# A change to a kernel

A Trainium2 kernel in raw Bass. Each change is traced through the code before it is run; then its result is given, and at the end why.

## The inputs

From the reference program:

~~~python
kernel_name = 'mk_sandwich_d1_jaxref_r4_061a62'
~~~

The reference program's inputs, by name, type and shape:

~~~text
L0_attn_hidden_states: float32 [2, 1024, 512]
L0_attn_w_qkv: float32 [512, 1536]
L0_attn_b_qkv: float32 [1536]
L0_attn_w_proj: float32 [512, 512]
L0_attn_b_proj: float32 [512]
L0_ffn_gate_w: float32 [8, 512]
L0_ffn_w1: float32 [8, 352, 512]
L0_ffn_w2: float32 [8, 512, 352]
L0_ffn_w3: float32 [8, 352, 512]
L0_ffn_sw1: float32 [352, 512]
L0_ffn_sw2: float32 [512, 352]
L0_ffn_sw3: float32 [352, 512]
L0_ffn_expert_bias: float32 [8]
~~~

## The kernel

This version passes the check below. Parts that the changes do not touch are left out, as marked.

~~~python
import math
from contextlib import ExitStack
import numpy as np
import concourse.bass as bass
from concourse import mybir
F32 = mybir.dt.float32
F32R = mybir.dt.float32r
BF16 = mybir.dt.bfloat16
U32 = mybir.dt.uint32
ALU = mybir.AluOpType
ACT = mybir.ActivationFunctionType
P = 128
B, S, D = 2, 1024, 512
HEADS, HD = 16, 32
GROUPS = HEADS // 4
STEPS = B * GROUPS
DC = D // P
CH = 512
HALVES = S // CH
CHUNKS = B * HALVES
TT = CH // P
QT = S // P
HID = 352
MT = 3
MROWS = [128, 128, HID - 256]
E = 8
EPS = 1e-5
MASKED = -1e30
QMID = 256
def slopes():
    start = 2.0 ** (-2.0 ** (-(math.log2(HEADS) - 3)))
    return np.array([start * start ** i for i in range(HEADS)], np.float32)
def constants():
# ... lines 34 to 39 left out
    return {
        "rel": rel,
        "pos": np.concatenate([pos_key, pos_query], 1),
        "slopes": np.broadcast_to(slopes().reshape(GROUPS, 1, 4), (GROUPS, P, 4)).copy(),
        "ident": np.eye(P, dtype=np.float32),
        "future": np.where(k > q, np.float32(MASKED), np.float32(0)),
# ... lines 46 to 48 left out
    def __init__(self, sem, per_turn):
        self.sem, self.per_turn, self.n, self.base = sem, per_turn, 0, 0
    def turn(self, index):
        assert self.n in (0, self.per_turn), self.n
        self.base, self.n = index * self.per_turn, 0
    def start(self, base):
        self.base, self.n = base, 0
    def post(self, ins):
        ins.then_inc(self.sem, 1)
        self.n += 1
    @property
    def count(self):
        return self.base + self.n
    def link(self, eng, ins):
        self.post(ins)
        eng.wait_ge(self.sem, self.count)
SCORE_UNITS = [(pair, qc, j) for pair in range(2) for qc in range(2) for j in range(4 * qc + 4)]
MAX_UNITS = [(h, i) for h in range(4) for k in range(QT // 2) for i in (QT - 1 - k, k)]
NS, NM = len(SCORE_UNITS), len(MAX_UNITS)
MAX_END = 0.79
def spread_maxima():
    work = [min(CH, CH * (qc + 1) - P * j) for _, qc, j in SCORE_UNITS]
    cost = [P * (i + 1) + P for _, i in MAX_UNITS]
    done, at, u = 0, [], 0
    for v in range(NS):
        share = sum(cost) * min(1, sum(work[:v + 1]) / (MAX_END * sum(work)))
        first = u
        while u < NM and done + cost[u] / 2 <= share:
            done, u = done + cost[u], u + 1
        at.append(range(first, u))
    assert u == NM
    return at
MAX_FROM = 12 - NM // DC
def max_in_a(g, d):
    n = (g - MAX_FROM) * DC + d
    return [n] if n >= 0 else []
def max_bank(u):
    return 2 * (u % 2)
def score_bank(v, e):
    return 3 + (2 * v + e) % 3
MAX_AT = spread_maxima()
PROJ_AT = [5, 7, 8, 10]
ROOTS_AT = [15, 20]
SPLIT_AT = 21
MAX_BY = 1 + max(v for v in range(NS) if MAX_AT[v])
def group_of(v):
    pair, qc, _ = SCORE_UNITS[v]
    return 2 * pair + qc
GROUP_LAST = [max(v for v in range(NS) if group_of(v) == g) for g in range(4)]
GROUP_END = {v: group_of(v) for v in range(NS) if v == NS - 1 or group_of(v + 1) != group_of(v)}
FIRST = [("tr", 0), ("tr", 1), ("gate",), ("logits",)]
LAST_BODY = [("hidden", -1, 0), ("route",), ("hidden", -1, 1), ("scores",), ("hidden", -1, 2),
# ... lines 101 to 107 left out
BODY = list(LAST_BODY)
# ... lines 109 to 117 left out
TENANTS = ("tr", "gate", "logits", "hidden", "scores", "spread", "proj")
class Turns:
    def __init__(self, plan, units_before, k=0):
        self.plan, self.before = plan, units_before
        self.units = [u for u in plan if u[0] in TENANTS]
        assert len(self.units) % 2 == 0
    def slot(self, u):
        return self.units.index(u) % 2
    def bank(self, u):
        return 4 + 2 * self.slot(u)
    def used(self, u):
        return self.before + self.units.index(u) + 1
    def freed(self, u):
        return self.half(self.before) + self.units.index(u) // 2 + 1
    def half(self, n):
        return n // 2 if isinstance(n, int) else self.halved
    def with_half(self, halved):
        self.halved = halved
        return self
def units_in(plan):
    return len([u for u in plan if u[0] in TENANTS])
PRO_UNITS, BODY_UNITS = units_in(FIRST), units_in(BODY)
def first_turns():
    return Turns(FIRST, 0)
def body_turns(c, last):
    turns = Turns(LAST_BODY if last else BODY, PRO_UNITS + c * BODY_UNITS)
    return turns.with_half(PRO_UNITS // 2 + c * (BODY_UNITS // 2))
A_CHAIN = 3
NORM_AT = 3
C_CHAIN_FIRST = 6
C_CHAIN_PROLOGUE = 7
C_CHAIN_ROUTE = 6
C_CHAIN_FINAL = 3
def build(nc, x_in, wqkv, bqk, bv, wp, bp, gate, w1, w3, w2, sw1, sw3, sw2, eb,
          rel, pos, slp_in, ident_in, future_in, iota_in, out):
    ctx = ExitStack()
    with ctx:
        def sem(name):
            return ctx.enter_context(nc.semaphore(name))
        def place(stack, name, shape, dt):
            return stack.enter_context(nc.sbuf_tensor(name, shape, dt))
        qk_d = nc.dram_tensor("qk_split", (STEPS, 2, 2, P, S), F32, kind="Internal").ap()
        v_d = nc.dram_tensor("v_rows", (CHUNKS, CH, D), F32, kind="Internal").ap()
        att_d = nc.dram_tensor("attended", (CHUNKS, GROUPS, P, CH), F32, kind="Internal").ap()
        x1_d = nc.dram_tensor("after_attention", (CHUNKS, P, TT, D), F32, kind="Internal").ap()
        rec_d = nc.dram_tensor("one_over_sums", (STEPS, 4, S), F32, kind="Internal").ap()
# ... lines 164 to 168 left out
        pos_b = place(ctx, "pos_b", [P, 16], F32)
        slp = [place(ctx, f"slp{n}", [P, 4], F32) for n in range(2)]
        key_bias = [place(ctx, f"key_bias{n}", [P, 4, 8], F32) for n in range(2)]
        rowmax = place(ctx, "rowmax", [P, 4, QT], F32)
# ... lines 173 to 191 left out
        with ExitStack() as a:
# ... lines 193 to 201 left out
            v_st = [v_st0, place(a, "v_st1", [P, QT, P], F32)]
            ones = place(a, "ones", [P, HD], F32)
            probs = place(a, "probs", [P, 3, 2, CH], F32)
            raw = place(a, "raw", [P, 2, HALVES, CH], F32)
# ... lines 206 to 248 left out
        ps = ctx.enter_context(nc.psum_tensor("ps", [P, 8, 512], F32))
# ... lines 250 to 270 left out
        a_xlo = sem("a_xlo")
        a_mm = sem("a_mm")
        a_hi = sem("a_hi")
        a_ev = sem("a_ev")
        qk_stored = [sem(f"qk_stored{n}") for n in range(4)]
        v_stored = [sem(f"v_stored{n}") for n in range(4)]
        b_tab = sem("b_tab")
        b_init = sem("b_init")
        b_rows_init = sem("b_rows_init")
        b_slopes = [sem(f"b_slopes{n}") for n in range(2)]
        b_in = [[sem(f"b_in{n}{pair}") for pair in range(2)] for n in range(2)]
        b_vin = [sem(f"b_vin{n}") for n in range(2)]
        b_alibi = sem("b_alibi")
        b_kbias = sem("b_kbias")
        b_s1 = sem("b_s1")
        b_max = sem("b_max")
# ... lines 287 to 317 left out
        x_free = sem("x_free")
        c_xn = sem("c_xn")
        c_xhi = sem("c_xhi")
        c_xT = sem("c_xT")
        c_first = sem("c_first")
        c_use = sem("c_use")
        c_free = [sem(f"c_free{n}") for n in range(2)]
        c_wsc = sem("c_wsc")
        c_schi = sem("c_schi")
        c_silu = sem("c_silu")
        c_ghi = sem("c_ghi")
        c_glo = sem("c_glo")
        c_down = sem("c_down")
        c_y = sem("c_y")
        c_out = sem("c_out")
        c_stored = sem("c_stored")
        block = ctx.enter_context(nc.Block())
        def wait_alone(eng, sem, value):
            eng.wait_ge(sem, value)
            eng.sem_inc(waited_alone, 1)
        @block.sync
        def _(sp):
            sp.dma_start(ident[:, :], ident_in).then_inc(ident_loaded, 16)
            wq = wqkv.rearrange("(d p) n -> p d n", p=P)
            x_chunks = x_in.rearrange("b (h t p) n -> (b h) p t n", h=HALVES, p=P)
            qk_chunks = qk_d.rearrange("(b g) t l p (h n) -> b h g t p l n", b=B, h=HALVES)
            def store_a(c, last):
                if not last:
                    wait_alone(sp, a_xn, c + 1)
                    sp.dma_start(x_a[:, :, :], x_chunks[c + 1]).then_inc(ax_in, 16)
                for g in range(12):
                    slot = g % 4
                    sp.wait_ge(a_ev, c * 12 + g + 1)
                    if g < 8:
                        sp.dma_start(qk_chunks[c // HALVES, c % HALVES, g % 4, g // 4],
                                     qk_out[:, slot, :, :].bitcast(F32)).then_inc(qk_stored[slot], 16)
                    else:
                        sp.dma_start(v_d[c, slot * P:(slot + 1) * P, :], v_out[:, slot, :]
                                     ).then_inc(v_stored[slot], 16)
            sp.dma_start(x_a[:, :, :], x_chunks[0]).then_inc(ax_in, 16)
            for third in range(3):
                sp.dma_start(wraw_third[third], wq[:, :, third * D:(third + 1) * D]
                             ).then_inc(wraw_in[third], 16)
            sp.dma_start(pos_b[:, :], pos).then_inc(b_tab, 16)
            sp.dma_start(bqk_a[:, :], bqk).then_inc(biases_in, 16)
            sp.dma_start(bv_a[:, :], bv).then_inc(biases_in, 16)
            v_steps = v_d.rearrange("(b c) (j p) (g d) -> b g p (c j) d", b=B, p=P, d=P)
            def load_values(it, par, pair):
                cols = slice(64 * pair, 64 * (pair + 1))
                sp.dma_start(v_st[par][:, :, cols], v_steps[it // GROUPS, it % GROUPS, :, :, cols]
                             ).then_inc(b_vin[par], 16)
            def load_pair(it, par, pair):
                if not (isinstance(it, int) and it < 2):
                    sp.wait_ge(b_pv, (it - 2) * NS + (pair + 1) * NS // 2)
                if pair == 0:
                    sp.dma_start(slp[par][:, :], slp_in[it % GROUPS]).then_inc(b_slopes[par], 16)
                heads = slice(2 * pair, 2 * pair + 2)
                for t, dst, halves in ((0, q_st[par], (0, 1, 0)), (1, k_st[par], (0, 0, 1))):
                    for r, l in enumerate(halves):
                        sp.dma_start(dst[HD * r:HD * (r + 1), heads, :].bitcast(F32),
                                     qk_d[it, t, l, 64 * pair:64 * (pair + 1), :]
                                     .rearrange("(h d) n -> d h n", d=HD)).then_inc(b_in[par][pair], 16)
                if not (isinstance(it, int) and it == 0):
                    load_values(it, par, pair)
            def store_rows(it, par):
                sp.wait_ge(b_shhi, it + 1)
                sp.dma_start(q_st[par][96:97, :, :].bitcast(F32).rearrange("p h (i n) -> p (h i) n", n=P),
                             shift_hi[:, :].bitcast(F32)).then_inc(b_rows, 16)
                sp.wait_ge(b_shlo, it + 1)
                sp.dma_start(q_st[par][97:98, :, :].bitcast(F32).rearrange("p h (i n) -> p (h i) n", n=P),
                             shift_lo[:, :].bitcast(F32)).then_inc(b_rows, 16)
            def store_pair(it, pair):
                sp.wait_ge(b_raw, 4 * it + 2 * pair + 2)
                if pair == 0 and not (isinstance(it, int) and it == 0):
                    sp.wait_ge(b_rec, it)
                for e in range(2):
                    row = 64 * pair + HD * e
                    sp.dma_start(sums[row:row + HD, :],
                                 raw[64 + HD * e:65 + HD * e, pair, :, :]
                                 .rearrange("p c (m n) -> p (c m) n", n=HD)).then_inc(sums_moved, 16)
                sp.dma_start(att_by_step(it)[64 * pair:64 * (pair + 1)], raw[0:64, pair, :, :]
                             ).then_inc(att_stored[pair], 16)
            def store_recips(it):
                sp.wait_ge(b_rec, it + 1)
                sp.dma_start(rec_d[it].rearrange("h (m n) -> (h m) n", n=HD), recips[:, :]
                             ).then_inc(sums_moved, 16)
            def att_by_step(it):
                return att_d.rearrange("(b c) g p n -> b g p c n", c=HALVES)[it // GROUPS, it % GROUPS]
            def sp_step(it, par, more=True, maxima=True, scores=True, invert=True):
                if more:
                    if isinstance(it, int) and it == 0:
                        sp.wait_ge(a_mm, 12 * CHUNKS)
                        load_values(0, 0, 0)
                        load_values(0, 0, 1)
                    load_pair(it + 1, 1 - par, 0)
                if scores:
                    store_pair(it - 1, 0)
                if maxima:
                    store_rows(it, par)
                if more:
                    load_pair(it + 1, 1 - par, 1)
                if scores:
                    store_pair(it - 1, 1)
                if scores and invert:
                    store_recips(it - 1)
            with sp.Fori(0, CHUNKS - 1) as c:
                store_a(c, False)
            sp.wait_ge(w_lo_done, 3)
            sp.wait_ge(a_xn, CHUNKS)
            sp.wait_ge(a_tr, CHUNKS * DC)
            for s in range(4):
                sp.wait_ge(qk_stored[s], 16 * 2 * HALVES)
                sp.wait_ge(v_stored[s], 16 * HALVES)
            sp.dma_start(rel_b[:, :], rel).then_inc(b_tab, 16)
            load_pair(0, 0, 0)
            load_pair(0, 0, 1)
            store_a(CHUNKS - 1, True)
            sp_step(0, 0, scores=False)
            sp_step(1, 1)
            for s in range(4):
                sp.wait_ge(qk_stored[s], 16 * 2 * CHUNKS)
                sp.wait_ge(v_stored[s], 16 * CHUNKS)
            with sp.Fori(1, STEPS // 2 - 1) as n:
                sp_step(2 * n, 0)
                sp_step(2 * n + 1, 1)
            sp_step(STEPS - 2, 0)
            out_chunks = out.rearrange("b (h t p) n -> (b h) p t n", h=HALVES, p=P)
            rec_chunks = rec_d.rearrange("(b g) h (c n) -> b c g h n", b=B, c=HALVES)
            def load_rec(c, r):
                for h in range(4):
                    sp.dma_start(rec_c[HD * h:HD * (h + 1), :, :],
                                 rec_chunks[c // HALVES, c % HALVES, 2 * r:2 * r + 2, h, :]
                                 .partition_broadcast(HD)
                                 ).then_inc(c_rec, 16)
            def load_att(c):
                sp.dma_start(att_c[:, :, :], att_d[c].rearrange("g p n -> p g n")).then_inc(c_att, 16)
            for n in range(2):
                sp.wait_ge(att_stored[n], 16 * GROUPS)
            sp.wait_ge(sums_moved, 16 * 5 * GROUPS)
            load_att(0)
            load_rec(0, 0)
            sp.dma_start(wp_c[:, :, :], wp.rearrange("(d p) n -> p d n", p=P)).then_inc(c_wp, 16)
            sp_step(STEPS - 1, 1, more=False, invert=False)
            sp.wait_ge(c_mul, 2)
            load_rec(0, 1)
            store_recips(STEPS - 2)
            sp.wait_ge(b_pv, (STEPS - 1) * NS)
            sp.wait_ge(b_max, STEPS * NM)
            sp.wait_ge(b_rows, 32 * STEPS)
            sp.dma_start(bp_c[:, :], bp).then_inc(c_wp, 16)
            sp.dma_start(x_c[:, :, :], x_chunks[0]).then_inc(c_x, 16)
            sp.dma_start(xs_raw, sw1.rearrange("(d p) n -> p d n", p=P)).then_inc(c_sraw[0], 16)
            sp.dma_start(gr_raw, sw3.rearrange("(d p) n -> p d n", p=P)).then_inc(c_sraw[1], 16)
            store_pair(STEPS - 1, 0)
            store_pair(STEPS - 1, 1)
            sp.wait_ge(b_pv, STEPS * NS)
            sp.dma_start(g_c[:, :, :], sw2.rearrange("m p n -> p m n")).then_inc(c_sraw[2], 16)
            sp.dma_start(gate_c[:, :, :], gate).then_inc(c_w, 16)
            sp.dma_start(eb_c[:, :], eb).then_inc(c_w, 16)
            sp.dma_start(iota_c[:, :], iota_in).then_inc(c_w, 16)
            store_recips(STEPS - 1)
            sp.wait_ge(c_x1, 1)
            sp.dma_start(x1_d[0], x_c[:, :, :]).then_inc(c_stored, 16)
            with sp.Fori(0, CHUNKS - 1) as c:
                sp.wait_ge(x_free, 1 + c)
                sp.wait_ge(c_stored, 16 * (1 + 2 * c))
                sp.dma_start(x_c[:, :, :], x_chunks[c + 1]).then_inc(c_x, 16)
                sp.wait_ge(c_proj, c + 1)
                load_att(c + 1)
                sp.wait_ge(c_mul, GROUPS * (c + 1))
                load_rec(c + 1, 0)
                sp.wait_ge(c_mul, GROUPS * (c + 1) + 2)
                load_rec(c + 1, 1)
                sp.wait_ge(c_x1, c + 2)
                sp.dma_start(x1_d[c + 1], x_c[:, :, :]).then_inc(c_stored, 16)
                sp.wait_ge(c_stored, 16 * (2 + 2 * c))
                sp.wait_ge(c_xn, c + 2)
                sp.dma_start(x_c[:, :, :], x1_d[c]).then_inc(c_x1in, 16)
                sp.wait_ge(c_out, c + 1)
                sp.dma_start(out_chunks[c], y_c[:, :, :]).then_inc(c_stored, 16)
            sp.wait_ge(x_free, CHUNKS)
            sp.dma_start(x_c[:, :, :], x1_d[CHUNKS - 1]).then_inc(c_x1in, 16)
            sp.wait_ge(c_out, CHUNKS)
            sp.dma_start(out_chunks[CHUNKS - 1], y_c[:, :, :]).then_inc(c_stored, 16)
            sp.wait_ge(c_stored, 16 * 2 * CHUNKS)
        @block.gpsimd
        def _(pool):
            pool.dma_start(future[:, :], future_in).then_inc(mask_in, 16)
            pool.wait_ge(wraw_in[2], 16)
            for e in range(E):
                pool.dma_start(w13r[:, e, 0, :, :], w1[e].rearrange("(d p) n -> p d n", p=P)
                               ).then_inc(routed_in, 16)
                pool.dma_start(w13r[:, e, 1, :, :], w3[e].rearrange("(d p) n -> p d n", p=P)
                               ).then_inc(routed_in, 16)
                pool.dma_start(w2r[:, e, :, :], w2[e].rearrange("m p n -> p m n")
                               ).then_inc(routed_in, 16)
            pool.wait_ge(b_tab, 32)
            pool.wait_ge(a_xn, CHUNKS)
            def alibi_table(it, par, h):
                if not (isinstance(it, int) and it == 0 and h < 2):
                    wait_alone(pool, b_max, (it * 4 + h - 1) * QT)
                pool.tensor_scalar(alibi[h % 2][:, :], rel_b[:, :], slp[par][:, h:h + 1], None,
                                   ALU.mult).then_inc(b_alibi, 1)
            def tables(it, par, n):
                pool.wait_ge(b_slopes[par], 16 * (n + 1))
                for h in range(2):
                    alibi_table(it, par, h)
                if not (isinstance(it, int) and it < 2):
                    wait_alone(pool, b_exp, 2 * NS * (it - 1))
                for h in range(4):
                    last = pool.tensor_scalar(key_bias[par][:, h, :], pos_b[:, 0:8],
                                              slp[par][:, h:h + 1], None, ALU.mult)
                last.then_inc(b_kbias, 1)
                for h in range(2, 4):
                    alibi_table(it, par, h)
            tables(0, 0, 0)
            pool.wait_ge(b_kbias, 1)
            pool.wait_ge(b_alibi, 4)
            pool.memset(k_st[0][96:98, :, :].bitcast(F32), 1.0).then_inc(b_rows_init, 1)
            pool.wait_ge(a_mm, 12 * CHUNKS)
            pool.memset(k_st[1][96:98, :, :].bitcast(F32), 1.0).then_inc(b_rows_init, 1)
            pool.wait_ge(b_rows_init, 2)
            pool.memset(ones[:, :], 1.0).then_inc(b_init, 1)
            tables(1, 1, 0)
            with pool.Fori(1, STEPS // 2) as n:
                tables(2 * n, 0, n)
                tables(2 * n + 1, 1, n)
            def normalise_heads(c):
                for g in range(GROUPS):
                    if g == 0:
                        wait_alone(pool, c_att, 16 * (c + 1))
                    if g % 2 == 0:
                        wait_alone(pool, c_rec, 16 * 4 * (2 * c + g // 2 + 1))
                    pool.tensor_tensor(att_c[:, g, :], att_c[:, g, :], rec_c[:, g % 2, :], ALU.mult
                                       ).then_inc(c_mul, 1)
            normalise_heads(0)
            pool.wait_ge(b_pv, STEPS * NS)
            pool.memset(scT_c[:, :].bitcast(F32), 0.0).then_inc(c_sel, 1)
            def low_halves(c):
                for m in range(MT):
                    r = MROWS[m]
                    wait_alone(pool, c_ghi, c * MT + m + 1)
                    pool.tensor_tensor(g_lo[0:r, m, :], g_c[0:r, m, :], g_hi[0:r, m, :],
                                       ALU.subtract).then_inc(c_glo, 1)
            with pool.Fori(0, CHUNKS - 1) as c:
                low_halves(c)
                normalise_heads(c + 1)
                wait_alone(pool, c_y1, c + 2)
                wait_alone(pool, c_x, 16 * (c + 2))
                for t in range(TT):
                    last = pool.tensor_tensor(x_c[:, t, :], y_c[:, t, :], x_c[:, t, :], ALU.add)
                last.then_inc(c_x1, 1)
                wait_alone(pool, c_y, c + 1)
                wait_alone(pool, c_x1in, 16 * (c + 1))
                for t in range(TT):
                    last = pool.tensor_tensor(y_c[:, t, :], y_c[:, t, :], x_c[:, t, :], ALU.add)
                last.then_inc(c_out, 1)
                wait_alone(pool, c_out, c + 1)
                pool.sem_inc(x_free, 1)
            low_halves(CHUNKS - 1)
            pool.wait_ge(routed_in, 16 * 3 * E)
        @block.scalar
        def _(act):
            def split_w(third):
                act.wait_ge(wraw_in[third], 16)
                act.copy(wqkv_hi[:, :, third * D:(third + 1) * D], wraw_third[third]
                         ).then_inc(w_hi_done, 1)
            def root_a(c):
                act.wait_ge(a_var, c + 1)
                act.activation(std_a[:, :], var_a[:, :], ACT.Sqrt).then_inc(a_std, 1)
            def high_a(c):
                for d in range(DC):
                    act.wait_ge(a_tr, c * DC + d + 1)
                    if d == 0 and not (isinstance(c, int) and c == 0):
                        act.wait_ge(a_mm, c * 12)
                    act.copy(xT_hi_a[:, d, :], ps[:, d, :]).then_inc(a_xhi, 1)
            act.wait_ge(ident_loaded, 16)
# ... lines 595 to 600 left out
            def act_a(c, last):
                for g in range(8):
                    act.wait_ge(a_mm, c * 12 + g + 1)
                    if g >= 4:
                        act.wait_ge(qk_stored[g % 4], (c * 2 + 1) * 16)
                    act.activation(qk_out[:, g % 4, 0, :], ps[:, 4 + g % 4, :], ACT.Identity,
                                   bias=bqk_a[:, g:g + 1]).then_inc(a_hi, 1)
                    if g == NORM_AT and not last:
                        root_a(c + 1)
                if not last:
                    high_a(c + 1)
                    for slot in range(4):
                        act.wait_ge(qk_stored[slot], (c + 1) * 32)
            act.wait_ge(biases_in, 32)
            with act.Fori(0, CHUNKS - 1) as c:
                act_a(c, False)
            act_a(CHUNKS - 1, True)
            def exps(it, par, v):
                pair, qc, j = SCORE_UNITS[v]
                q0 = max(P * j, CH * qc)
                width = CH * (qc + 1) - q0
                if v == 0:
                    act.wait_ge(b_kbias, it + 1)
                for e in range(2):
                    act.wait_ge(b_st, (it * NS + v) * 2 + e + 1)
                    if e == 0 and not (v < 3 and isinstance(it, int) and it == 0):
                        act.wait_ge(b_pv, it * NS + (v - 2))
                    act.activation(probs[:, v % 3, e, 0:width], ps[:, score_bank(v, e), 0:width], ACT.Exp,
                                   bias=key_bias[par][:, 2 * pair + e, j - 4 * qc + 4:j - 4 * qc + 5],
                                   scale=1.0 / HD).then_inc(b_exp, 1)
            def shift_rows(it):
                act.wait_ge(b_shT, it + 1)
                if not (isinstance(it, int) and it == 0):
                    act.wait_ge(b_rows, 32 * it)
                act.copy(shift_hi[:, :], ps[0:4 * QT, 0, 0:P]).then_inc(b_shhi, 1)
            def root(n):
                act.wait_ge(c_var, n)
                act.activation(std_c[:, :], var_c[:, :], ACT.Sqrt).then_inc(c_std, 1)
            def split_high(k):
                act.wait_ge(c_sraw[k], 16)
                act.copy(s13_hi[:, k, :, :], (xs_raw, gr_raw)[k]).then_inc(c_shi, 1)
            def copy_out(it, g):
                act.wait_ge(b_pv, it * NS + GROUP_LAST[g] + 1)
                if g % 2 == 0 and not (isinstance(it, int) and it == 0):
                    act.wait_ge(att_stored[g // 2], 16 * it)
                    if g == 0:
                        act.wait_ge(sums_moved, 16 * (5 * it - 1))
                act.copy(raw[:, g // 2, g % 2, :], ps[:, 6 + g % 2, :]).then_inc(b_raw, 1)
            def act_step(it, par, maxima=True, scores=True):
                for v in range(NS):
                    for n, at in enumerate(ROOTS_AT):
                        if not maxima and v == at:
                            root(n + 1)
                    if not maxima and v in (SPLIT_AT, SPLIT_AT + 1):
                        split_high(v - SPLIT_AT)
                    if scores:
                        exps(it - 1, 1 - par, v)
                        if v - 2 in GROUP_END:
                            copy_out(it - 1, GROUP_END[v - 2])
                    if v == MAX_BY + 1 and maxima:
                        shift_rows(it)
                if scores:
                    copy_out(it - 1, 3)
            shift_rows(0)
# ... lines 665 to 668 left out
            with act.Fori(1, STEPS // 2) as n:
                act_step(2 * n, 0)
                act_step(2 * n + 1, 1)
            act_step(STEPS, 0, maxima=False)
            act.wait_ge(b_pv, STEPS * NS)
            act.copy(sel_c[0:HD, :], ident[0:HD, 0:E]).then_inc(c_sel, 1)
            act.copy(sel_c[HD:HD + E, :], ident[HD:HD + E, HD:HD + E]).then_inc(c_sel, 1)
            def act_units(w, c, nxt, roots):
                for u in w.plan:
                    if u[0] == "root":
                        root(roots + 1 + u[1])
                    if u[0] not in ("tr", "gate", "logits", "hidden", "scores"):
                        continue
                    slot, bank = w.slot(u), w.bank(u)
                    if u == ("tr", 0) and c is not None:
                        act.wait_ge(c_free[w.slot(("spread", E - 1))], w.freed(("spread", E - 1)))
                    if u[0] != "hidden":
# ... lines 686 to 692 left out
                    elif u[0] == "logits":
                        act.activation(sc_c[:, :, :],
                                       ps[:, bank, 0:TT * E].rearrange("p (t e) -> p t e", e=E),
                                       ACT.Sigmoid).then_inc(c_free[slot], 1)
                    elif u[0] == "scores":
                        act.copy(scT_c[0:E, :], ps[0:E, bank, :]).then_inc(c_schi, 1)
                    else:
# ... lines 700 to 720 left out
            with act.Fori(0, CHUNKS - 1) as c:
                act_units(body_turns(c, False), c, c + 1, 2 + 3 * c)
                root(5 + 3 * c)
            act_units(body_turns(CHUNKS - 1, True), CHUNKS - 1, None, None)
            root(3 * CHUNKS)
        @block.vector
        def _(dve):
# ... lines 728 to 746 left out
            def low_a(c):
                for d in range(DC):
                    dve.wait_ge(a_xhi, c * DC + d + 1)
                    dve.tensor_tensor(xT_lo_a[:, d, :], ps[:, d, :], xT_hi_a[:, d, :],
                                      ALU.subtract).then_inc(a_xlo, 1)
            def split_w(third):
                dve.wait_ge(w_hi_done, third + 1)
                dve.tensor_tensor(wqkv_lo[:, :, third * D:(third + 1) * D], wraw_third[third],
                                  wqkv_hi[:, :, third * D:(third + 1) * D], ALU.subtract
                                  ).then_inc(w_lo_done, 1)
            def row_max(it, u):
                h, i = MAX_UNITS[u]
                width = P * (i + 1)
                if u % QT == 0:
                    dve.wait_ge(b_alibi, it * 4 + h + 1)
                if u == 0 and not (isinstance(it, int) and it == 0):
                    dve.wait_ge(b_shift, it)
                wait_alone(dve, b_s1, it * NM + u + 1)
                scores = ps[:, max_bank(u):max_bank(u) + 2, :].rearrange("p a b -> p (a b)")[:, 0:width]
                dve.tensor_tensor_reduce(
                    scores, scores,
                    alibi[h % 2][:, S - width:S], 1.0, -3e38, ALU.add, ALU.max,
                    rowmax[:, h, i:i + 1]).then_inc(b_max, 1)
            def shifts(it, par):
                dve.wait_ge(b_max, it * NM + NM)
                if not (isinstance(it, int) and it == 0):
                    dve.wait_ge(b_shT, it)
                for h in range(4):
                    last = dve.scalar_tensor_tensor(
                        out=shift[:, h, :], in0=pos_b[:, 8:16], scalar=slp[par][:, h:h + 1],
                        in1=rowmax[:, h, :], op0=ALU.mult, op1=ALU.subtract)
                last.then_inc(b_shift, 1)
            def shift_low(it):
                dve.wait_ge(b_shhi, it + 1)
                dve.tensor_tensor(shift_lo[:, :], ps[0:4 * QT, 0, 0:P], shift_hi[:, :], ALU.subtract
                                  ).then_inc(b_shlo, 1)
            def product_out(c, g):
                slot = g % 4
                if g < 8:
                    dve.wait_ge(a_hi, c * 8 + g + 1)
                    dve.scalar_tensor_tensor(
                        out=qk_out[:, slot, 1, :], in0=ps[:, 4 + slot, :],
                        scalar=bqk_a[:, g:g + 1], in1=qk_out[:, slot, 0, :],
                        op0=ALU.add, op1=ALU.subtract).then_inc(a_ev, 1)
                else:
                    dve.wait_ge(a_mm, c * 12 + g + 1)
                    dve.tensor_tensor(v_out[:, slot, :], ps[:, 4 + slot, :], bv_a[:, :],
                                      ALU.add).then_inc(a_ev, 1)
            def dve_a(c):
                for g in range(12):
                    product_out(c, g)
                    if g == NORM_AT:
                        norm_a(c + 1)
                low_a(c + 1)
                for slot in range(4):
                    dve.wait_ge(v_stored[slot], 16 * (c + 1))
            def last_dve_a(c):
                for g in range(12):
                    for d in range(DC):
                        for u in max_in_a(g, d):
                            if u == 0:
                                dve.wait_ge(b_tab, 32)
                            row_max(0, u)
                        if d == 1 and g:
                            product_out(c, g - 1)
                product_out(c, 11)
# ... lines 813 to 820 left out
            def invert_sums(it):
                dve.wait_ge(sums_moved, 16 * (5 * it + 4))
                dve.reciprocal(recips[:, :], sums[:, :]).then_inc(b_rec, 1)
            def dve_step(it, par, maxima=True):
                for v in range(NS):
                    if v == 4 and not (isinstance(it, int) and it < 2):
                        invert_sums(it - 2)
                    if maxima:
                        for u in MAX_AT[v]:
                            row_max(it, u)
                        if v == MAX_BY:
                            shifts(it, par)
                        if v == MAX_BY + 1:
                            shift_low(it)
# ... lines 835 to 840 left out
            def split_low(k):
                dve.wait_ge(c_shi, k + 1)
                if k < 2:
                    dve.tensor_tensor(s13_lo[:, k, :, :], (xs_raw, gr_raw)[k], s13_hi[:, k, :, :],
                                      ALU.subtract).then_inc(c_slo, 1)
                else:
                    dve.tensor_tensor(s2_lo[:, :, :], g_c[:, :, :], s2_hi[:, :, :], ALU.subtract
                                      ).then_inc(c_slo, 1)
            def gathered(n):
                wait_alone(dve, c_chain, cc.count)
                for t in range(TT):
                    last = dve.bn_aggr(mv_c[:, t, :], st_c[:, t, :])
                cc.link(dve, last)
                dve.tensor_scalar(var_c[:, :], mv_c[:, :, 1], EPS, None, ALU.add).then_inc(c_var, 1)
            def inverted(n):
                dve.wait_ge(c_std, n)
                cc.link(dve, dve.reciprocal(rstd_c[:, :], std_c[:, :]))
            def normed(t, dst, src):
                return dve.tensor_scalar(dst, src, mv_c[:, t, 0:1], rstd_c[:, t:t + 1],
                                         ALU.subtract, ALU.mult)
            def proj_out(w, u, nxt, stored):
                slot, tiles = w.slot(u), range(2 * u[1], 2 * u[1] + 2)
                if u[1] == 0 and stored is not None:
                    dve.wait_ge(c_stored, stored)
                dve.wait_ge(c_use, w.used(u))
# ... lines 866 to 873 left out
            def norm(n, nxt, roots):
# ... lines 875 to 881 left out
                elif n == 2:
                    if isinstance(nxt, int):
                        dve.wait_ge(c_x, 16)
                        dve.wait_ge(c_y1, 1)
# ... lines 886 to 943 left out
            def dve_units(w, c, nxt, roots, stored):
                for u in w.plan:
# ... lines 946 to 953 left out
                    elif u[0] == "tr":
# ... lines 955 to 958 left out
                        last.then_inc(c_free[w.slot(u)], 1)
                    elif u[0] == "scores":
                        dve.wait_ge(c_schi, c + 1)
                        dve.tensor_tensor(scT_c[HD:HD + E, :], ps[0:E, w.bank(u), :], scT_c[0:E, :],
# ... lines 963 to 986 left out
            def final(c, roots):
                dve.wait_ge(c_down, (c + 1) * (E + 1))
                for t in range(TT):
                    last = dve.bn_stats(st_c[:, t, :], ps[:, t, :])
                cc.post(last)
                gathered(TT)
                inverted(roots + 1)
                for t in range(TT):
                    last = normed(t, y_c[:, t, :], ps[:, t, :])
                last.then_inc(c_y, 1)
# ... lines 997 to 1002 left out
            with dve.Fori(0, CHUNKS - 1) as c:
                cc.start(C_CHAIN_FIRST + c * per_body)
                dve_units(body_turns(c, False), c, c + 1, 2 + 3 * c, 16 * (1 + 2 * c))
                final(c, 4 + 3 * c)
                assert cc.n == per_body, cc.n
# ... lines 1008 to 1017 left out
        def _(pe):
            def split_product(dst, terms, start=True, stop=True):
                for n, (lhsT, rhs) in enumerate(terms):
                    last = pe.matmul(dst, lhsT, rhs, start=start and n == 0,
                                     stop=stop and n == len(terms) - 1)
                return last
            def max_scores(it, u, par):
                h, i = MAX_UNITS[u]
                width = P * (i + 1)
                if u == 0 and not (isinstance(it, int) and it == 0):
                    pe.wait_ge(b_shlo, it)
                if not (u < 2 and isinstance(it, int) and it == 0):
                    pe.wait_ge(b_max, it * NM + (u - 1))
                for c in range(0, width, 512):
                    w = min(512, width - c)
                    last = pe.matmul(ps[:, max_bank(u) + c // 512, 0:w],
                                     q_st[par][0:96, h, i * P:(i + 1) * P],
                                     k_st[par][0:96, h, c:c + w], start=True, stop=True)
                last.then_inc(b_s1, 1)
            def transposes_a(c):
                pe.wait_ge(a_xn, c + 1)
                for d in range(DC):
                    for t in range(TT):
                        last = pe.transpose(ps[:, d, t * P:(t + 1) * P],
                                            xn_a[:, t, d * P:(d + 1) * P], ident[:, :])
                    last.then_inc(a_tr, 1)
            def pe_a(c, first, last):
                for g in range(12):
                    if g == 8 and not last:
                        transposes_a(c + 1)
                    if g % 4 == 0 and first:
                        pe.wait_ge(w_lo_done, g // 4 + 1)
                    if not (isinstance(c, int) and c == 0 and g < 4):
                        pe.wait_ge(a_ev, c * 12 + g - 3)
                    for d in range(DC):
# ... lines 1053 to 1065 left out
                        if d == DC - 1:
                            product.then_inc(a_mm, 1)
                        for u in max_in_a(g, d) if last else ():
                            if u == 0:
# ... lines 1070 to 1074 left out
            transposes_a(0)
            pe_a(0, True, False)
            with pe.Fori(1, CHUNKS - 1) as c:
                pe_a(c, False, False)
            pe_a(CHUNKS - 1, False, True)
            pe.wait_ge(a_ev, 12 * CHUNKS)
            pe.wait_ge(consts_b, 1)
            pe.wait_ge(mask_in, 16)
            def scores_of(it, v, par):
                pair, qc, j = SCORE_UNITS[v]
                q0 = max(P * j, CH * qc)
                width = CH * (qc + 1) - q0
                for e in range(2):
                    h = 2 * pair + e
                    if not (2 * v + e < 3 and isinstance(it, int) and it == 0):
                        pe.wait_ge(b_exp, (it * NS + v) * 2 + e - 2)
                    last = pe.matmul(ps[:, score_bank(v, e), 0:width], k_st[par][0:98, h, j * P:(j + 1) * P],
                                     q_st[par][0:98, h, q0:q0 + width], start=True, stop=P * j != q0)
                    if P * j == q0:
                        last = pe.matmul(ps[:, score_bank(v, e), 0:P], identb[:, :], future[:, :],
                                         start=False, stop=True)
                    last.then_inc(b_st, 1)
            def values_of(it, v, par):
                pair, qc, j = SCORE_UNITS[v]
                g = group_of(v)
                q0 = max(P * j, CH * qc)
                width = CH * (qc + 1) - q0
                if j == 0 and not (g < 2 and isinstance(it, int) and it == 0):
                    pe.wait_ge(b_raw, it * 4 + (g - 1))
                for e in range(2):
                    pe.wait_ge(b_exp, (it * NS + v) * 2 + e + 1)
                    h = 2 * pair + e
                    for row, lhsT in ((HD * e, v_st[par][:, j, HD * h:HD * (h + 1)]),
                                      (64 + HD * e, ones[:, :])):
                        last = pe.matmul(ps[row:row + HD, 6 + g % 2, q0 - CH * qc:CH], lhsT,
                                         probs[:, v % 3, e, 0:width], start=j == 0,
                                         stop=j == 4 * qc + 3, tile_position=(0, row))
                last.then_inc(b_pv, 1)
            def project_first(t):
                if t == 0:
                    pe.wait_ge(c_wp, 32)
                    pe.wait_ge(c_mul, GROUPS)
                    pe.wait_ge(b_max, STEPS * NM)
                    pe.wait_ge(b_shlo, STEPS)
                if t == 3:
                    pe.wait_ge(p_out, 1)
                for g in range(GROUPS):
                    last = pe.matmul(ps[:, t % 3, :], att_c[:, g, t * P:(t + 1) * P], wp_c[:, g, :],
                                     start=g == 0, stop=g == GROUPS - 1)
                last.then_inc(p_proj, 1)
                if t == TT - 1:
                    pe.wait_ge(p_proj, TT)
                    pe.sem_inc(c_proj, 1)
            def transpose_shifts(it):
                pe.wait_ge(b_shift, it + 1)
                pe.transpose(ps[0:4 * QT, 0, 0:P], shift[:, :, :].rearrange("p h i -> p (h i)"),
                             ident[:, :]).then_inc(b_shT, 1)
            def pe_step(it, par, n, maxima=True, scores=True):
                if scores:
                    if isinstance(it, int) and it == 1:
                        pe.wait_ge(b_init, 1)
                        pe.wait_ge(b_rows_init, 2)
                    pe.wait_ge(b_vin[1 - par], 32 * (n + par))
                    pe.wait_ge(b_rows, 32 * it)
                for v in range(NS):
                    if not maxima and v in PROJ_AT:
                        project_first(PROJ_AT.index(v))
                    if scores:
                        scores_of(it - 1, v, 1 - par)
                    if maxima:
                        for u in MAX_AT[v]:
                            if u == 0:
                                pe.wait_ge(b_in[par][0], 6 * 16 * (n + 1))
                            if u == NM // 2:
                                pe.wait_ge(b_in[par][1], 6 * 16 * (n + 1))
                            max_scores(it, u, par)
                    if scores and v:
                        values_of(it - 1, v - 1, 1 - par)
                    if maxima and v == MAX_BY + 1:
                        transpose_shifts(it)
                if scores:
                    values_of(it - 1, NS - 1, 1 - par)
            transpose_shifts(0)
            pe_step(1, 1, 0)
            with pe.Fori(1, STEPS // 2) as n:
                pe_step(2 * n, 0, n)
                pe_step(2 * n + 1, 1, n)
            pe_step(STEPS, 0, STEPS // 2, maxima=False)
            pe.wait_ge(b_raw, 4 * STEPS)
            def down(w, c, e):
                if e < 0:
                    pe.wait_ge(x_free, c + 1)
                    pe.wait_ge(c_slo, 3)
                for m in range(MT):
                    r = MROWS[m]
                    if e < 0:
                        pe.wait_ge(c_glo, c * MT + m + 1)
                    else:
                        u = ("hidden", e, m)
                        pe.wait_ge(c_free[w.slot(u)], w.freed(u))
                    for t in range(TT):
                        tok = slice(t * P, (t + 1) * P)
                        if e < 0:
                            last = split_product(
                                ps[:, t, :],
                                [(g_hi[0:r, m, tok], s2_hi[0:r, m, :]),
                                 (g_hi[0:r, m, tok], s2_lo[0:r, m, :]),
                                 (g_lo[0:r, m, tok], s2_hi[0:r, m, :])], start=m == 0, stop=False)
                        else:
                            last = pe.matmul(ps[:, t, :], gr[0:r, e % 2, m, tok], w2r[0:r, e, m, :],
                                             start=False, stop=e == E - 1 and m == MT - 1)
                last.then_inc(c_down, 1)
            def pe_units(w, c, nxt):
                for u in w.plan:
                    if u[0] == "down":
                        down(w, c, u[1])
                    if u[0] not in TENANTS:
                        continue
                    bank, slot = w.bank(u), w.slot(u)
                    n = w.units.index(u)
                    if not (c is None and n < 2):
                        pe.wait_ge(c_free[slot], w.freed(u) - 1)
                    if u[0] == "proj":
                        pe.wait_ge(c_mul, GROUPS * (nxt + 1))
                        for t in range(2 * u[1], 2 * u[1] + 2):
                            for g in range(GROUPS):
                                last = pe.matmul(ps[:, bank + t % 2, :], att_c[:, g, t * P:(t + 1) * P],
                                                 wp_c[:, g, :], start=g == 0, stop=g == GROUPS - 1)
                    elif u[0] == "tr":
                        pe.wait_ge(c_xn, nxt + 1)
                        for d in range(2 * u[1], 2 * u[1] + 2):
                            for t in range(TT):
                                last = pe.transpose(ps[:, bank + d % 2, t * P:(t + 1) * P],
                                                    y_c[:, t, d * P:(d + 1) * P], ident[:, :])
                    elif u[0] == "gate":
                        pe.wait_ge(c_xT, (nxt + 1) * DC)
# ... lines 1211 to 1214 left out
                    elif u[0] == "logits":
                        v = ("gate",)
                        wait_alone(pe, c_free[w.slot(v)], w.freed(v))
                        for t in range(TT):
                            last = pe.transpose(ps[:, bank, t * E:(t + 1) * E],
                                                logT_c[:, t * P:(t + 1) * P], ident[0:E, 0:E])
                    elif u[0] == "scores":
                        pe.wait_ge(c_wsc, c + 1)
                        for t in range(TT):
                            last = pe.transpose(ps[0:E, bank, t * P:(t + 1) * P], wsc_c[:, t, :],
                                                ident[:, :])
                    elif u[0] == "spread":
                        v = ("scores",)
                        pe.wait_ge(c_free[w.slot(v)], w.freed(v))
                        last = pe.matmul(ps[:, bank, :], sel_c[:, u[1]:u[1] + 1].to_broadcast([HD + E, P]),
# ... lines 1230 to 1260 left out
            with pe.Fori(0, CHUNKS - 1) as c:
                pe_units(body_turns(c, False), c, c + 1)
            pe_units(body_turns(CHUNKS - 1, True), CHUNKS - 1, None)
def kernel(**inputs):
# ... lines 1265 to 1268 left out
    def columns(w):
        return np.ascontiguousarray(np.swapaxes(w, -1, -2))
    def rows_padded(w):
        w = columns(w)
        w = np.pad(w, [(0, 0)] * (w.ndim - 2) + [(0, pad), (0, 0)])
        return w.reshape(*w.shape[:-2], MT, P, D)
# ... lines 1275 to 1292 left out
    arrays = {k: np.ascontiguousarray(v) for k, v in arrays.items()}
    nc = _bacc.Bacc("TRN2", target_bir_lowering=False, num_devices=1)
    args = [nc.dram_tensor(f"in_{k}", v.shape, mybir.dt.from_np(v.dtype), kind="ExternalInput").ap()
            for k, v in arrays.items()]
    args.append(nc.dram_tensor("y", (B, S, D), F32, kind="ExternalOutput").ap())
# ... lines 1298 to 1301 left out
~~~

## The check

Each version is built for the chip and then run in the instruction-level simulator with its race detector on. The run must end, and the outputs must be finite and agree with the reference within bounds. A version can fail by a data race, a semaphore race, a deadlock, NaN or inf, wrong values, a read of memory that it has not written, or a refusal by the build. The simulator fills memory that was never written with NaN and refuses most reads of bytes that still belong to an earlier tile.

## Change 1, to the kernel above

~~~diff
--- before.py
+++ after.py
@@ -366,11 +366,13 @@
                 cols = slice(64 * pair, 64 * (pair + 1))
                 sp.dma_start(v_st[par][:, :, cols], v_steps[it // GROUPS, it % GROUPS, :, :, cols]
                              ).then_inc(b_vin[par], 16)
+            def load_slopes(it, par):
+                sp.dma_start(slp[par][:, :], slp_in[it % GROUPS]).then_inc(b_slopes[par], 16)
             def load_pair(it, par, pair):
                 if not (isinstance(it, int) and it < 2):
                     sp.wait_ge(b_pv, (it - 2) * NS + (pair + 1) * NS // 2)
-                if pair == 0:
-                    sp.dma_start(slp[par][:, :], slp_in[it % GROUPS]).then_inc(b_slopes[par], 16)
+                if pair == 0 and not (isinstance(it, int) and it < 2):
+                    load_slopes(it, par)
                 heads = slice(2 * pair, 2 * pair + 2)
                 for t, dst, halves in ((0, q_st[par], (0, 1, 0)), (1, k_st[par], (0, 0, 1))):
                     for r, l in enumerate(halves):
@@ -405,10 +407,6 @@
                 return att_d.rearrange("(b c) g p n -> b g p c n", c=HALVES)[it // GROUPS, it % GROUPS]
             def sp_step(it, par, more=True, maxima=True, scores=True, invert=True):
                 if more:
-                    if isinstance(it, int) and it == 0:
-                        sp.wait_ge(a_mm, 12 * CHUNKS)
-                        load_values(0, 0, 0)
-                        load_values(0, 0, 1)
                     load_pair(it + 1, 1 - par, 0)
                 if scores:
                     store_pair(it - 1, 0)
@@ -429,10 +427,17 @@
                 sp.wait_ge(qk_stored[s], 16 * 2 * HALVES)
                 sp.wait_ge(v_stored[s], 16 * HALVES)
             sp.dma_start(rel_b[:, :], rel).then_inc(b_tab, 16)
+            load_slopes(0, 0)
             load_pair(0, 0, 0)
             load_pair(0, 0, 1)
+            load_slopes(1, 1)
             store_a(CHUNKS - 1, True)
-            sp_step(0, 0, scores=False)
+            store_rows(0, 0)
+            sp.wait_ge(a_mm, 12 * CHUNKS)
+            load_values(0, 0, 0)
+            load_pair(1, 1, 0)
+            load_values(0, 0, 1)
+            load_pair(1, 1, 1)
             sp_step(1, 1)
             for s in range(4):
                 sp.wait_ge(qk_stored[s], 16 * 2 * CHUNKS)
@@ -535,10 +540,13 @@
             pool.wait_ge(b_alibi, 4)
             pool.memset(k_st[0][96:98, :, :].bitcast(F32), 1.0).then_inc(b_rows_init, 1)
             pool.wait_ge(a_mm, 12 * CHUNKS)
+            pool.wait_ge(b_rows_init, 1)
+            pool.memset(ones[:, :], 1.0).then_inc(b_init, 1)
+            tables(1, 1, 0)
+            pool.wait_ge(b_kbias, 2)
+            pool.wait_ge(b_alibi, 8)
             pool.memset(k_st[1][96:98, :, :].bitcast(F32), 1.0).then_inc(b_rows_init, 1)
             pool.wait_ge(b_rows_init, 2)
-            pool.memset(ones[:, :], 1.0).then_inc(b_init, 1)
-            tables(1, 1, 0)
             with pool.Fori(1, STEPS // 2) as n:
                 tables(2 * n, 0, n)
                 tables(2 * n + 1, 1, n)
@@ -1133,8 +1141,7 @@
                 if scores:
                     if isinstance(it, int) and it == 1:
                         pe.wait_ge(b_init, 1)
-                        pe.wait_ge(b_rows_init, 2)
-                    pe.wait_ge(b_vin[1 - par], 32 * (n + par))
+                        pe.wait_ge(b_rows_init, 1)
                     pe.wait_ge(b_rows, 32 * it)
                 for v in range(NS):
                     if not maxima and v in PROJ_AT:
@@ -1149,6 +1156,8 @@
                                 pe.wait_ge(b_in[par][1], 6 * 16 * (n + 1))
                             max_scores(it, u, par)
                     if scores and v:
+                        if v == 1:
+                            pe.wait_ge(b_vin[1 - par], 32 * (n + par))
                         values_of(it - 1, v - 1, 1 - par)
                     if maxima and v == MAX_BY + 1:
                         transpose_shifts(it)
@@ -1156,6 +1165,7 @@
                     values_of(it - 1, NS - 1, 1 - par)
             transpose_shifts(0)
             pe_step(1, 1, 0)
+            pe.wait_ge(b_rows_init, 2)
             with pe.Fori(1, STEPS // 2) as n:
                 pe_step(2 * n, 0, n)
                 pe_step(2 * n + 1, 1, n)
~~~

### Trace

1. The hunks, in the diff's order.
 - `load_slopes` is split out of `load_pair`. `load_pair` now calls it only when `it` is not an integer below 2. Touched: `slp[par]`, `b_slopes[par]`.
 - `sp_step` loses the `it == 0` block: the wait `a_mm` ≥ 12*CHUNKS and both `load_values(0, 0, …)`.
 - The SP prologue calls `load_slopes(0, 0)` and `load_slopes(1, 1)` itself. After `store_a` the order becomes `store_rows(0, 0)`, the `a_mm` wait, values pair 0, `load_pair(1, 1, 0)`, values pair 1, `load_pair(1, 1, 1)`.
 - Pool: after `a_mm` come a wait `b_rows_init` ≥ 1, the `ones` memset, `tables(1, 1, 0)`, waits `b_kbias` ≥ 2 and `b_alibi` ≥ 8, then the `k_st[1][96:98]` memset.
 - PE: the entry of step 1 needs `b_rows_init` ≥ 1 instead of 2. The `b_vin` wait moves to v == 1. A wait `b_rows_init` ≥ 2 stands before the loop.

2. Constants: CHUNKS = 4, GROUPS = 4, STEPS = 8, QT = 8, NS = 2*(4+8) = 24, NM = 32.

3. Are slopes loaded once per step? Steps 0 and 1 get the explicit calls. `load_pair(2, 0, 0)` in `sp_step(1, 1)` has an integer 2, so it loads. Inside Fori the step is symbolic, so `isinstance` is false and it loads too. `load_pair(7, 1, 0)` comes from `sp_step(STEPS - 2, 0)`. Each `b_slopes[par]` therefore rises four times by 16, and `tables` waits for 16*(n+1) with n = 0..3. The counts agree.

4. Is `slp[1]` free when it is loaded before the last A chunk? It is its own tensor in `ctx`, and no earlier access to it is printed. Its first readers are `tables(1, 1, 0)`, behind `b_slopes[1]` ≥ 16, and `shifts(1, 1)`, reached through `b_alibi`. The next write, step 3, waits for `b_pv` ≥ 24+12. Step 1's exponentials need `b_kbias` ≥ 2 and the shifted rows, so both readers are behind it.

5. Can `store_rows(0, 0)` block the loads behind it for ever? It needs `b_shhi` and `b_shlo` at 1. Those come from `transpose_shifts(0)`, which needs `b_shift` ≥ 1, hence `b_max` ≥ 32, from the step-0 maxima issued in the last `pe_a`. Those maxima use `q_st[0]` and `k_st[0]`, loaded before `store_a`. The last chunk's evacuations need stores from `store_a`, already issued. The alibi tables of step 0 need only `slp[0]` and `b_tab`. Nothing printed in that chain uses `v_st` or step 1's pair. The setters of `consts_b` and part of the last DVE A pass are left out.

6. Is `store_rows(0, 0)` safe ahead of the `a_mm` wait? It writes `q_st[0]` rows 96 and 97 after the shift values exist. PE transposed those shifts after finishing all of `pe_a` in order, so the A products are already behind that path. The row loads write partitions 0:96 only. The reader, `scores_of(0, …)`, stands behind `b_rows` ≥ 32, two full DMA increments.

7. Do the reordered value and pair loads keep their guards? All four calls follow `sp.wait_ge(a_mm, 12 * CHUNKS)`, so what the A phase used is protected as the removed block protected it. Their DRAM sources are batch 0, covered by the `qk_stored` and `v_stored` waits before `load_pair(0, …)`. For `it = 1`, `load_pair` also loads `v_st[1]`, through `b_vin[1]`.

8. The moved `b_vin` wait: at step 1, par = 1 and n = 0, so PE waits for `b_vin[0]` ≥ 32. Only `values_of` reads `v_st`, and its first call is at v == 1, directly behind the wait. Can a step-2 load fill the count early? `load_values(2, 0, 0)` needs `b_pv` ≥ 12, which lies after the wait. At a middle trip, step 4 (n = 2, par 0), `b_vin[1]` ≥ 64 covers steps 1 and 3. At the last, step 8 with n = 4, 128 covers steps 1, 3, 5, 7. The DMA page of the Trainium skill requires the full count when two DMAs share a semaphore, and 32 is the full count for both halves.

9. Could PE at v == 0 or 1 starve before that wait? The maxima of v = 0 need `b_in[1][0]` ≥ 96, six DMAs of `load_pair(1, 1, 0)`, which SP issues without a wait. The second half of the values and pair 1 follow, also with none. SP reaches `sp_step(1, 1)`, which blocks on `b_pv` ≥ 12, only after all of them.

10. Pool order: does holding back the second memset deadlock? `tables(1, 1, 0)` waits for `b_max` at 24 and 32 for heads 0 and 1, both met by step 0. It writes `key_bias[1]` with no `b_exp` wait, since 1 < 2. Heads 2 and 3 wait for `b_max` at 40 and 48. Those come from `row_max(1, 0..15)`, which need `b_alibi` 5 and 6 (posted) and PE's `max_scores(1, …)`. PE is in step 1, whose entry needs `b_init` ≥ 1 and `b_rows_init` ≥ 1, both posted before `tables(1, 1, 0)`. Had the entry still needed 2 there would be a cycle; `pe.wait_ge(b_rows_init, 1)` closes it.

11. Who reads `k_st[1][96:98]`, and when? `max_scores` reads `[0:96]` only. `scores_of(1, …)` reads `[0:98]`, first in `pe_step(2, 0)`, after the added `pe.wait_ge(b_rows_init, 2)`. Pool reaches that memset after `b_alibi` 8, which depends on step 1 maxima and not on step 2. The DMA writing `k_st[1]` stays in partitions 0:96, so the late memset overlaps neither it nor the maxima reads.

12. Can `b_rows_init` ≥ 1 be met by the wrong memset? Pool waits for 1 before issuing the second increment, so 1 always means `k_st[0]`. Step 0's scores read `k_st[0][96:98]`, covered. The GPSIMD page warns that consecutive Pool instructions do not order the cores; here `alibi` rewrites go through `b_max`, whose producer waited on the earlier `b_alibi`, and the memset targets are separate tensors.

13. `ones` is written after `a_mm` ≥ 48, as it was, and `b_init` ≥ 1 gates PE's read. `b_kbias` reaches 2 and `b_alibi` 8 exactly after step 1's tables, so the new Pool waits meet no other increment. No operand changes engine or memory kind, and no buffer grows.

14. Weighing: no count, buffer or order above came out broken. The riskiest new access is the late memset of `k_st[1][96:98]`, with PE already inside step 1; it is closed by `pe.wait_ge(b_rows_init, 2)` before the loop. Residual risk lies in omitted lines. The forecast is that the version passes.

Verdict before the run: it passes the check (chance of passing: 90 in 100).

### Result

The version passed the check.

## Why change 1 passed

A near version failed with a data race:

~~~text
RaceCondition: Serialization hazard (Pool instruction with Q7 core 0 writing SBUF partitions 96-111 then Pool instruction with Q7 core 6 writing SBUF partitions 96-111): the earlier instruction is Pool instruction #39 and engine Pool is only synchronized with Pool instructions through #38 when the current instruction issues; two Q7 cores both reading, or both writing, the same 16 SBUF partitions at the same time can corrupt data and hang the Pool engine (seen on trn2 hardware). Make the Pool engine wait for the earlier instruction's completion before it issues the current one.
Earlier instruction:
[cut]
~~~

From that version to this one:

~~~diff
--- before.py
+++ after.py
@@ -367,9 +367,11 @@
                 sp.dma_start(v_st[par][:, :, cols], v_steps[it // GROUPS, it % GROUPS, :, :, cols]
                              ).then_inc(b_vin[par], 16)
+            def load_slopes(it, par):
+                sp.dma_start(slp[par][:, :], slp_in[it % GROUPS]).then_inc(b_slopes[par], 16)
             def load_pair(it, par, pair):
                 if not (isinstance(it, int) and it < 2):
                     sp.wait_ge(b_pv, (it - 2) * NS + (pair + 1) * NS // 2)
-                if pair == 0:
-                    sp.dma_start(slp[par][:, :], slp_in[it % GROUPS]).then_inc(b_slopes[par], 16)
+                if pair == 0 and not (isinstance(it, int) and it < 2):
+                    load_slopes(it, par)
                 heads = slice(2 * pair, 2 * pair + 2)
                 for t, dst, halves in ((0, q_st[par], (0, 1, 0)), (1, k_st[par], (0, 0, 1))):
@@ -426,6 +428,8 @@
                 sp.wait_ge(v_stored[s], 16 * HALVES)
             sp.dma_start(rel_b[:, :], rel).then_inc(b_tab, 16)
+            load_slopes(0, 0)
             load_pair(0, 0, 0)
             load_pair(0, 0, 1)
+            load_slopes(1, 1)
             store_a(CHUNKS - 1, True)
             store_rows(0, 0)
@@ -537,4 +541,5 @@
             pool.memset(k_st[0][96:98, :, :].bitcast(F32), 1.0).then_inc(b_rows_init, 1)
             pool.wait_ge(a_mm, 12 * CHUNKS)
+            pool.wait_ge(b_rows_init, 1)
             pool.memset(ones[:, :], 1.0).then_inc(b_init, 1)
             tables(1, 1, 0)
~~~

The easiest place to break is on Pool, where the `ones` memset now follows the `k_st[0][96:98]` memset directly. In a Pool compute instruction the Q7 cores are counted from the operand's start partition. The memset that starts at 96 is therefore done by core 0, while `ones[:, :]`, which starts at 0, has core 6 on partitions 96-111. The GPSIMD page says consecutive Pool instructions are no barrier between cores. The message gives the deciding rule: two cores writing the same 16 partitions need a wait for completion between them.

The near version lacked only `pool.wait_ge(b_rows_init, 1)` on Pool. Its `a_mm` wait says nothing about the earlier memset. The message's pair, core 0 then core 6 on 96-111, fits these two memsets; instruction #39 is likely the `k_st[0]` one.

Before the change, two memsets starting at 96 stood next to each other, with `pool.wait_ge(b_rows_init, 2)` ahead of `ones`. In this version the second memset is fenced on both sides: `b_kbias` 2 and `b_alibi` 8 before it, `b_rows_init` 2 after it. The first keeps its old `b_kbias` 1 and `b_alibi` 4 waits. The simulator pass does not settle chip behaviour.

The trace in hindsight. Step 12 came nearest but missed the deciding rule. It read the added wait as only sorting the semaphore's increments, and closed the Pool doubt with "the memset targets are separate tensors". That does not close it: the hazard is about cores and partitions, and separate tensors on 96-111 still conflict. Step 14's "The riskiest new access is the late memset of `k_st[1][96:98]`" is false as well: the near run failed, likely, at `k_st[0]` followed by `ones`. Step 5's "The alibi tables of step 0 need only `slp[0]` and `b_tab`" is false too: Pool also waits for `a_xn` at CHUNKS before them, and `alibi_table` waits for `b_max` at 8 and 16 for heads 2 and 3; the maxima of heads 0 and 1 meet those two waits, so the step's conclusion stands. The recounted values in steps 2, 3, 8, 9 and 10 hold. The cycle named in step 10 was not run. The pass settles, for the simulator, the moved `b_vin` wait, the slope loads and the left-out parts in step 5.

To carry over. When Pool instructions are reordered, compare the start partitions of neighbours: if they differ and different Q7 cores then touch the same 16 partitions, look for a Pool wait on the earlier one's completion, even when the tensors differ.
